# Value transposes moved from TensorE to a DMA block move plus a VectorE 32x32 transpose, and the feed-forward square sums taken by transpose and reduce

A Trainium2 kernel in raw Bass, reviewed for correctness before it was run.

## The reference

~~~python
import numpy as np
import jax
import jax.numpy as jnp
def _softmax(x, axis=-1):
    return jax.nn.softmax(x, axis=axis)
def _gelu(x):
    return jax.nn.gelu(x, approximate=True)
def _silu(x):
    return jax.nn.silu(x)
def _sigmoid(x):
    return jax.nn.sigmoid(x)
def _layernorm(x, axis=-1, eps=1e-05):
    m = jnp.mean(x, axis=axis, keepdims=True)
    v = jnp.var(x, axis=axis, keepdims=True)
    return (x - m) / jnp.sqrt(v + eps)
def _scatter_add(tgt, idx, src, axis=0):
    return tgt.at[idx].add(src)
def _segment_sum(src, seg, n):
    return jax.ops.segment_sum(src, seg, n)
kernel_name = 'mk_sandwich_d1_jaxref_r8_1482c4'
def setup_inputs(seed: int=0):
    np.random.seed(seed)
    _w = jnp.asarray
    def _L0_attn_setup():
        import jax, jax.numpy as jnp
        import numpy as np
        B, N, E = (2, 256, 256)
        H, D = (16, 128)
        BASE = 10000.0
        def rope(t, offset=0):
            d = t.shape[-1]
            pos = jnp.arange(t.shape[1], dtype=jnp.float32) + offset
            inv = BASE ** (-jnp.arange(0, d, 2, dtype=jnp.float32) / d)
            ang = pos[:, None] * inv[None, :]
            cos = jnp.cos(ang)[None, :, None, :]
            sin = jnp.sin(ang)[None, :, None, :]
            t1, t2 = (t[..., :d // 2], t[..., d // 2:])
            return jnp.concatenate([t1 * cos - t2 * sin, t2 * cos + t1 * sin], axis=-1)
        key = jax.random.key(seed)
        ks = jax.random.split(key, 6)
        s = lambda k, shape, fan: jax.random.normal(k, shape, jnp.float32) / np.sqrt(fan)
        return {'x': jax.random.normal(ks[0], (B, N, E), jnp.float32), 'Wq': s(ks[1], (H * D, E), E), 'Wkv': s(ks[2], (2 * D, E), E), 'Wkvh': s(ks[3], (2 * H, E), E), 'Wg': s(ks[4], (2 * H, E), E), 'Wout': s(ks[5], (E, H * D), H * D)}
    _L0_attn_in = _L0_attn_setup()
    def _L0_ffn_setup():
        import jax, jax.numpy as jnp
        import numpy as np
        GROUP_SIZE = 64
        def ternary_quant(w_fp32, g=GROUP_SIZE):
            w = w_fp32.astype(jnp.bfloat16)
            w_g = w.reshape(-1, g)
            scale = jnp.clip(jnp.mean(jnp.abs(w_g), axis=-1, keepdims=True), 1e-08, None)
            q = jnp.clip(jnp.round(w_g / scale), -1, 1)
            w_hat = (q * scale).reshape(w.shape)
            return w + jax.lax.stop_gradient(w_hat - w)
        def rms_norm(x):
            eps = jnp.finfo(x.dtype).eps.astype(jnp.float32)
            xf = x.astype(jnp.float32)
            inv = jax.lax.rsqrt(jnp.mean(xf * xf, axis=-1, keepdims=True) + eps)
            return (xf * inv).astype(x.dtype)
        key = jax.random.key(seed)
        k1, k2, k3 = jax.random.split(key, 3)
        B, S, D = (2, 256, 256)
        H = 4 * D
        x = jax.random.normal(k1, (B, S, D), dtype=jnp.float32).astype(jnp.bfloat16)
        w_gate_up = jax.random.normal(k2, (2 * H, D), dtype=jnp.float32) * 0.02
        w_proj = jax.random.normal(k3, (D, H), dtype=jnp.float32) * 0.02
        return {'x': x, 'w_gate_up': w_gate_up, 'w_proj': w_proj}
    _L0_ffn_in = _L0_ffn_setup()
    _d = {'L0_attn_x': _L0_attn_in['x'], 'L0_attn_Wq': _L0_attn_in['Wq'], 'L0_attn_Wkv': _L0_attn_in['Wkv'], 'L0_attn_Wkvh': _L0_attn_in['Wkvh'], 'L0_attn_Wg': _L0_attn_in['Wg'], 'L0_attn_Wout': _L0_attn_in['Wout'], 'L0_ffn_w_gate_up': _L0_ffn_in['w_gate_up'], 'L0_ffn_w_proj': _L0_ffn_in['w_proj']}
    _x0 = _d['L0_attn_x']
    _d['L0_attn_x'] = jax.random.normal(jax.random.fold_in(jax.random.key(seed), 1), (16, 256, 256), dtype=_x0.dtype)
    del _x0
    return _d
def reference(L0_attn_x, L0_attn_Wq, L0_attn_Wkv, L0_attn_Wkvh, L0_attn_Wg, L0_attn_Wout, L0_ffn_w_gate_up, L0_ffn_w_proj):
    def _L0_attn_ref(x, Wq, Wkv, Wkvh, Wg, Wout):
        import jax, jax.numpy as jnp
        import numpy as np
        B, N, E = (2, 256, 256)
        H, D = (16, 128)
        BASE = 10000.0
        def rope(t, offset=0):
            d = t.shape[-1]
            pos = jnp.arange(t.shape[1], dtype=jnp.float32) + offset
            inv = BASE ** (-jnp.arange(0, d, 2, dtype=jnp.float32) / d)
            ang = pos[:, None] * inv[None, :]
            cos = jnp.cos(ang)[None, :, None, :]
            sin = jnp.sin(ang)[None, :, None, :]
            t1, t2 = (t[..., :d // 2], t[..., d // 2:])
            return jnp.concatenate([t1 * cos - t2 * sin, t2 * cos + t1 * sin], axis=-1)
        b, n, _ = x.shape
        q = (x @ Wq.T).reshape(b, n, H, D)
        kv = x @ Wkv.T
        kv_head = x @ Wkvh.T
        g = x @ Wg.T
        log_f = jnp.concatenate([jnp.zeros((b, 1, 2 * H), jnp.float32), jax.nn.log_sigmoid(g)], axis=1)
        log_f_cumsum = jnp.cumsum(log_f, axis=1)[:, :-1]
        kv_head = kv_head * jnp.exp(log_f_cumsum)
        kv_head = jnp.cumsum(kv_head, axis=1)
        kp, vp = (kv[..., :D], kv[..., D:])
        kh, vh = (kv_head[..., :H], kv_head[..., H:])
        k = jnp.einsum('bnd,bnh->bnhd', kp, kh)
        v = jnp.einsum('bnd,bnh->bnhd', vp, vh)
        q = rope(q)
        k = rope(k)
        scale = 1.0 / np.sqrt(D)
        scores = jnp.einsum('bnhd,bmhd->bhnm', q, k) * scale
        mask = jnp.tril(jnp.ones((n, n), bool))
        scores = jnp.where(mask[None, None], scores, -jnp.inf)
        p = jax.nn.softmax(scores, axis=-1)
        o = jnp.einsum('bhnm,bmhd->bnhd', p, v).reshape(b, n, H * D)
        return o @ Wout.T
    def _L0_ffn_ref(x, w_gate_up, w_proj):
        import jax, jax.numpy as jnp
        import numpy as np
        GROUP_SIZE = 64
        def ternary_quant(w_fp32, g=GROUP_SIZE):
            w = w_fp32.astype(jnp.bfloat16)
            w_g = w.reshape(-1, g)
            scale = jnp.clip(jnp.mean(jnp.abs(w_g), axis=-1, keepdims=True), 1e-08, None)
            q = jnp.clip(jnp.round(w_g / scale), -1, 1)
            w_hat = (q * scale).reshape(w.shape)
            return w + jax.lax.stop_gradient(w_hat - w)
        def rms_norm(x):
            eps = jnp.finfo(x.dtype).eps.astype(jnp.float32)
            xf = x.astype(jnp.float32)
            inv = jax.lax.rsqrt(jnp.mean(xf * xf, axis=-1, keepdims=True) + eps)
            return (xf * inv).astype(x.dtype)
        wq_gu = ternary_quant(w_gate_up)
        gu = jnp.einsum('bsd,hd->bsh', x, wq_gu)
        gate, up = jnp.split(gu, 2, axis=-1)
        h = jax.nn.silu(gate) * up
        hn = rms_norm(h)
        wq_p = ternary_quant(w_proj)
        return jnp.einsum('bsh,dh->bsd', hn, wq_p)
    x = L0_attn_x
    x = x + _layernorm(_L0_attn_ref(_layernorm(x, axis=-1), L0_attn_Wq, L0_attn_Wkv, L0_attn_Wkvh, L0_attn_Wg, L0_attn_Wout), axis=-1)
    x = x + _layernorm(_L0_ffn_ref(_layernorm(x, axis=-1), L0_ffn_w_gate_up, L0_ffn_w_proj), axis=-1)
    return x
_drawn_inputs = setup_inputs
def setup_inputs(seed=0):
    import zlib
    import numpy as np
    out = dict(_drawn_inputs(seed))
    spreads = {}
    factors = {}
    for name, (base, spread) in spreads.items():
        noise = np.random.default_rng([zlib.crc32(name.encode()), seed]).standard_normal(out[name].shape)
        drawn = base * np.exp(spread * noise) if base else spread * noise
        out[name] = jnp.asarray(drawn.astype(out[name].dtype))
    for name, factor in factors.items():
        out[name] = (out[name] * factor).astype(out[name].dtype)
    return out
~~~

## The kernel before

This version passed the check below.

Parts that the change does not touch are left out, as marked.

~~~python
from contextlib import ExitStack
import numpy as np
import concourse.bass as bass
from concourse import mybir
F32 = mybir.dt.float32
F32R = mybir.dt.float32r
BF16 = mybir.dt.bfloat16
ACT = mybir.ActivationFunctionType
ALU = mybir.AluOpType
AX = mybir.AxisListType
P = 128
BATCH, N, E = 16, 256, 256
H, D = 16, 128
FF = 4 * E
GROUP = 64
LN_EPS = 1e-5
RMS_EPS = float(np.finfo(np.float32).eps)
ROPE_BASE = 10000.0
NT = N // P
ET = E // P
TILES = BATCH * NT
HP = 2
PAIRS = H // HP
STEPS = BATCH * PAIRS
FT = FF // P
MASKED = -1e30
ARENA = 15360
LAG = dict(project=0, cos=0, swap=0, key=0, rope=1, score=1, softmax=2, turn=3, value=4, out=5)
DRAIN = LAG["out"] + 3
VH_STEP = 1
FRONT = dict(move=-1, turn=0, split=0, split_lo=1, keys=1, gates=2, gates_one=2, key_swap=2, key_cos=3, key_sin=3, key_rope=4,
             decay_a=3, decay_b=4, coef=5, weigh=5, sum=5, store=6, made=5, taken=5, turned=6, values_hi=7, values_lo=7, vh=7)
AHEAD = dict(stats_a=3, stats_b=4, invert=5, norm_a=6, norm_b=6, move=7)
FIRST = dict(stats_a=0, stats_b=0, invert=0, norm_a=1, norm_b=1, turn=2, split=2, split_lo=3, keys=3, gates=4,
             gates_one=4, key_swap=4, key_cos=5, key_sin=6, key_rope=6, decay_a=5, decay_b=6, coef=6, weigh=6, sum=6,
             store=6, values=6, values_hi=7, values_lo=7, vh_late=7)
TAIL = dict(copy=5, stats=7, invert=9, norm_a=11, norm_b=12, add=14)
TAIL_LAST = dict(copy=5, stats=6, invert=6, norm_a=7, norm_b=7, add=7)
FLAG = dict(stats=0, norm=1, turn=1, up=2, sum=3, down=3, z=3, out=4)
FDRAIN = FLAG["out"]
FLEAD = 8
UNIT0 = dict(stats=-4, invert=-3, norm_a=-2, norm_b=-1, turn=0, split=0, split_lo=1, up=PAIRS + 1, multiply=PAIRS + 2)
FSTART = PAIRS + 1
FC = 2
WSTEP = dict(cast=5, sum=6, scale=7, above=9, below=10, decide=14, sign=16, change=17, finish=18, turn=23, copy=23,
             store_chunk=23, next_load=13)
CHUNKS = 6
ROUND = 2 * PAIRS
ROWS_STEP = 1
KH_LEAD = 2
PLACE_DVE = {PAIRS - 6: 0, PAIRS - 4: 1, PAIRS - 2: 2, PAIRS: 3}
PLACE_POOL = {PAIRS: 4, PAIRS + 1: 5}
def sandwich_kernel(nc, x, wq, wkv, wkvh, wg, wout, wgu, wproj, rope, out):
    ctx = ExitStack()
    with ctx:
        def sb(name, shape, dt=F32):
            return ctx.enter_context(nc.sbuf_tensor(name, shape, dt))
        def sem(name):
            return ctx.enter_context(nc.semaphore(name))
        X = sb("X", [P, TILES, E])
# ... lines 61 to 108 left out
        T = [carve(HP, 3 * P) for _ in range(2)]
# ... lines 110 to 131 left out
        QF = 4
# ... lines 133 to 170 left out
        ln1_minus, ln2_minus = small[:, 90:92], small[:, 92:94]
        ln1_bias, ln2_bias = small[:, 86:88], small[:, 88:90]
        x2_stat = small3[:, 0:12].rearrange("p (t a) -> p t a", a=6)
        x2_agg = small3[:, 12:16].rearrange("p (t a) -> p t a", a=2)
        x2_rstd = small3[:, 16:18]
        z_stat = small3[:, 18:30].rearrange("p (t a) -> p t a", a=6)
        z_agg = small3[:, 30:34].rearrange("p (t a) -> p t a", a=2)
        z_rstd = small3[:, 34:36]
        z_floor = [small3[:, 36 + 2 * i:38 + 2 * i] for i in range(2)]
        x2_minus, x2_bias = small3[:, 40:42], small3[:, 42:44]
        z_minus, z_bias = small3[:, 44:46], small3[:, 46:48]
        minus_one = small3[:, 48:50]
        rows_dram = nc.dram_tensor("w_rows", [CHUNKS + 1, P, FF], F32, kind="Internal").ap()
        tern_dram = nc.dram_tensor("w_tern_t", [CHUNKS, P, FF // 2], F32, kind="Internal").ap()
        kh_dram = nc.dram_tensor("kh_rows", [BATCH, H, N], F32, kind="Internal").ap()
        psum = ctx.enter_context(nc.psum_tensor("psum", [P, 8, 512], F32))
        bank = [psum[:, i, :] for i in range(8)]
        Q_BANK, O_BANK, Y_BANK, F_BANK = bank[0], bank[5], bank[6], bank[7]
        S_BANK, PT_BANK = bank[1:3], bank[3:5]
        Z_BANK = [bank[4], bank[6]]
        heads = lambda ap, n: ap.rearrange("p (h n) -> p h n", n=n)
        by_rows = lambda rows, t: rows.rearrange("p t e -> p (t e)").rearrange("p (b k t c) -> p t k b c", b=4, k=ET, t=NT)[:, t]
        by_blocks = lambda x_tile: x_tile.rearrange("p (k b c) -> p k b c", k=ET, b=4)
        moved_in = moved[:, :].rearrange("p (a g c) -> p g a c", a=4, c=P // 4)
        turned_out = F_BANK.rearrange("p (g q a) -> p g a q", a=4, q=P // 4)
# ... lines 196 to 199 left out
        w_in = {k: sem(f"w_in_{k}") for k in ("q0", "q1", "kv", "hg", "o")}
        w_turned, w_hi_done, w_lo_done = sem("w_turned"), sem("w_hi_done"), sem("w_lo_done")
        ln1_stats, ln1_aggr, ln1_eps, ln1_inv, ln1_biased, ln1_done = (
            sem(f"ln1_{k}") for k in ("stats", "aggr", "eps", "inv", "biased", "done"))
        xt_turned, xt_hi_done, xt_lo_done = sem("xt_turned"), sem("xt_hi_done"), sem("xt_lo_done")
        x_moved = sem("x_moved")
        kg_ready, k_swapped, k_cos_done, k_sin_done, k_ready = (
            sem(k) for k in ("kg_ready", "k_swapped", "k_cos_done", "k_sin_done", "k_ready"))
        gate_exp, gate_one, decay_done, coef_done, kvw_done, cum_done = (
            sem(k) for k in ("gate_exp", "gate_one", "decay_done", "coef_done", "kvw_done", "cum_done"))
        v_ready, v_hi_done, v_lo_done, vh_turned, vh_copied = (
            sem(k) for k in ("v_ready", "v_hi_done", "v_lo_done", "vh_turned", "vh_copied"))
        v_made, v_taken = sem("v_made"), sem("v_taken")
        kh_stored, kh_spread = sem("kh_stored"), sem("kh_spread")
        y_copied, ln2_stats, ln2_aggr, ln2_eps, ln2_inv, ln2_biased = (
            sem(k) for k in ("y_copied", "ln2_stats", "ln2_aggr", "ln2_eps", "ln2_inv", "ln2_biased"))
        ln2_done, x1_done = sem("ln2_done"), sem("x1_done")
        ln1_neg, ln2_neg = sem("ln1_neg"), sem("ln2_neg")
        last_lo_done = sem("last_lo_done")
        q_ready, q_swapped, q_cosined, q_sined, q_roped = (
            sem(k) for k in ("q_ready", "q_swapped", "q_cosined", "q_sined", "q_roped"))
        kh_in = [sem(f"kh_in{i}") for i in range(4)]
        k_scaled = sem("k_scaled")
        s_ready, s_max, p_exp, p_inv, p_ready = (
            sem(k) for k in ("s_ready", "s_max", "p_exp", "p_inv", "p_ready"))
        pt_ready, pt_hi_done, pt_lo_done, o_ready, o_hi_done, o_lo_done, y_added = (
            sem(k) for k in ("pt_ready", "pt_hi_done", "pt_lo_done", "o_ready", "o_hi_done", "o_lo_done", "y_added"))
        wt_rows, wt_in, wt_stored, wt_back = (sem(f"wt_{k}") for k in ("rows", "in", "stored", "back"))
        wt_cast, wt_summed, wt_scaled, wt_above, wt_compared, wt_decided, wt_signed, wt_changed, wt_done, wt_turned, wt_copied = (
            sem(f"wt_{k}") for k in ("cast", "summed", "scaled", "above", "compared", "decided", "signed", "changed", "done",
                                     "turned", "copied"))
        wgu_placed, wpr_placed = sem("wgu_placed"), sem("wpr_placed")
        x2_moved = sem("x2_moved")
        x2_stats, x2_aggr, x2_eps, x2_neg, x2_inv, x2_biased, x2_norm, x2_turned, x2_hi_done, x2_lo_done = (
            sem(f"x2_{k}") for k in ("stats", "aggr", "eps", "neg", "inv", "biased", "norm", "turned", "hi_done",
                                     "lo_done"))
        gate_ready, up_ready, gate_silu, h_ready, h_squared, ht_hi_done, ht_lo_done = (
            sem(k) for k in ("gate_ready", "up_ready", "gate_silu", "h_ready", "h_squared", "ht_hi_done", "ht_lo_done"))
        h_added, h_summed, sum_ready, z_floored, z_ready = (
            sem(k) for k in ("h_added", "h_summed", "sum_ready", "z_floored", "z_ready"))
        z_stats, z_aggr, z_eps, z_neg, z_inv, z_biased, z_norm, res_done = (
            sem(k) for k in ("z_stats", "z_aggr", "z_eps", "z_neg", "z_inv", "z_biased", "z_norm", "res_done"))
        tile_done = sem("tile_done")
        stored = [sem(f"stored{i}") for i in range(2)]
        block = ctx.enter_context(nc.Block())
        def at_least(eng, s, value):
            if not (isinstance(value, int) and value <= 0):
                eng.wait_ge(s, value)
        def pair_at(g0, s, lag):
            g = g0 + (s - lag)
            if isinstance(g0, int) and not 0 <= g < STEPS:
                return None
            return g, (s - lag) % PAIRS, s < lag
        def front_at(g0, s, stage):
            if g0 == 0 and FIRST.get(stage) == s:
                return PAIRS
# ... lines 256 to 310 left out
        LATER, LATER_STEPS = 2 + QF // 2, (4, 7, 11, 15, 17, 18)
        FIRST_BANK = S_BANK[1]
# ... lines 313 to 334 left out
        def _(sp):
# ... lines 336 to 374 left out
            def batch(g0, par, steps):
                for s in range(steps):
                    if isinstance(g0, int) and g0 == STEPS - PAIRS and s == 0:
                        sp.wait_ge(wt_in, 16 + 16 * CHUNKS)
                        sp.wait_ge(wt_stored, 16 + 16 * CHUNKS)
                        for c in range(CHUNKS):
                            sp.dma_start(w_final[c], tern_dram[c]).then_inc(wt_back, 16)
                    c0 = front_at(g0, s, "store")
                    if c0 is not None:
                        store_kh(c0, 1 - par)
                    if not is_first(g0, s) and not is_first(g0, s - 1):
                        spread_kh(g0, s + KH_LEAD)
                    c0 = front_at(g0, s, "move")
                    if c0 is not None:
                        sp.wait_ge(ln1_done, c0 + PAIRS)
                        at_least(sp, xt_turned, c0)
                        spread_blocks(xn, x_moved)
                    if isinstance(g0, int) and g0 == 0 and s >= ROWS_STEP and s < ROWS_STEP + CHUNKS:
                        c = min(1 + s - ROWS_STEP, CHUNKS - 1)
                        o, i_ = rows_dram[1 + s - ROWS_STEP], pr_rows[c - (CHUNKS - ET)] if c >= CHUNKS - ET else gu_rows[c]
                        if c < CHUNKS - ET:
                            o = o.rearrange("p (t e) -> p t e", e=E)
                        sp.dma_start(o, i_).then_inc(wt_rows, 16)
                    if isinstance(g0, int) and g0 == 0 and s == PAIRS - 1:
                        sp.wait_ge(w_turned, len(turns))
                        sp.dma_start(w_stage.rearrange("p (t e) -> p t e", e=E), gu_rows[0]).then_inc(wt_in, 16)
                        sp.dma_start(X[:, half:TILES, :], tile_rows[:, half:TILES, :]).then_inc(x_rest, 16)
                    c0 = chunk_at(g0, s, "next_load")
                    if c0 is not None:
                        rows = rows_flat[bass.ds(address(c0 * (P * FF // ROUND) + P * FF // 2), P * FF)]
                        sp.wait_ge(wt_rows, 16 * CHUNKS)
                        sp.dma_start(w_stage, rows.rearrange("(p f) -> p f", f=FF)).then_inc(wt_in, 16)
                    c0 = chunk_at(g0, s, "store_chunk")
                    if c0 is not None:
                        rows = tern_flat[bass.ds(address(c0 * (P * FF // 2 // ROUND) - P * FF // 4), P * FF // 2)]
                        sp.wait_ge(wt_copied, chunks_done(c0) + ROUND)
                        sp.dma_start(rows.rearrange("(p f) -> p f", f=FF // 2), w_turned_bf).then_inc(wt_stored, 16)
            store_kh(0, 0)
            for p in range(1, KH_LEAD + 2):
# ... lines 414 to 436 left out
        def _(pool):
            nc.gpsimd.memset(minus_half[:, :], -0.5).then_inc(zeroed, 1)
            nc.gpsimd.memset(ident[:, :], 0.0).then_inc(zeroed, 1)
            nc.gpsimd.memset(ident_bf[:, :], 0.0).then_inc(zeroed, 1)
            nc.gpsimd.memset(eps[:, :], LN_EPS).then_inc(zeroed, 1)
            nc.gpsimd.memset(mask[:, :], 0.0).then_inc(zeroed, 1)
            nc.gpsimd.memset(minus_one, -1.0).then_inc(zeroed, 1)
# ... lines 444 to 450 left out
            def invert_x(c0):
                pool.wait_ge(ln1_aggr, c0 + PAIRS)
                at_least(pool, ln1_done, c0)
                nc.gpsimd.tensor_tensor(ln1_rstd, ln1_agg[:, :, 1], eps[:, 0:1].to_broadcast([P, NT]), ALU.add)\
                    .then_inc(ln1_eps, PAIRS)
                nc.gpsimd.tensor_tensor(ln1_minus, ln1_agg[:, :, 0], minus_one, ALU.mult).then_inc(ln1_neg, PAIRS)
                pool.wait_ge(ln1_eps, c0 + PAIRS)
                nc.gpsimd.tensor_tensor(ln1_rstd, ln1_rstd, minus_half[:, 0:NT], ALU.pow).then_inc(ln1_inv, PAIRS)
                pool.wait_ge(ln1_inv, c0 + PAIRS)
                pool.wait_ge(ln1_neg, c0 + PAIRS)
                nc.gpsimd.tensor_tensor(ln1_bias, ln1_minus, ln1_rstd, ALU.mult).then_inc(ln1_biased, PAIRS)
            def key_sin(c0):
                pool.wait_ge(k_swapped, c0 + PAIRS)
                nc.gpsimd.tensor_tensor(k_swap, k_swap, sink, ALU.mult).then_inc(k_sin_done, PAIRS)
            def key_rope(c0, par):
                pool.wait_ge(k_sin_done, c0 + PAIRS)
                pool.wait_ge(k_cos_done, c0 + PAIRS)
                at_least(pool, k_scaled, c0 - PAIRS)
                nc.gpsimd.tensor_tensor(keys[par], k_cos, k_swap, ALU.add).then_inc(k_ready, PAIRS)
            def invert_y(c0):
                pool.wait_ge(ln2_aggr, c0 + PAIRS)
                nc.gpsimd.tensor_tensor(ln2_rstd, ln2_agg[:, :, 1], eps[:, 0:1].to_broadcast([P, NT]), ALU.add)\
                    .then_inc(ln2_eps, PAIRS)
                nc.gpsimd.tensor_tensor(ln2_minus, ln2_agg[:, :, 0], minus_one, ALU.mult).then_inc(ln2_neg, PAIRS)
                pool.wait_ge(ln2_eps, c0 + PAIRS)
                nc.gpsimd.tensor_tensor(ln2_rstd, ln2_rstd, minus_half[:, 0:NT], ALU.pow).then_inc(ln2_inv, PAIRS)
                pool.wait_ge(ln2_inv, c0 + PAIRS)
                pool.wait_ge(ln2_neg, c0 + PAIRS)
                nc.gpsimd.tensor_tensor(ln2_bias, ln2_minus, ln2_rstd, ALU.mult).then_inc(ln2_biased, PAIRS)
            def residual(c0):
                pool.wait_ge(ln2_done, c0 + 2 * PAIRS)
                xs = x_tiles(c0)
                nc.gpsimd.tensor_tensor(xs, xs, y_norm, ALU.add).then_inc(x1_done, PAIRS)
            def queries_sin(g0, s):
                at = pair_at(g0, s, LAG["rope"])
                if at:
                    g, p, _ = at
                    swap, spread = q_swap[p % 2], sinq.unsqueeze(1).to_broadcast([P, HP, N])
                    pool.wait_ge(q_swapped, g + 1)
                    nc.gpsimd.tensor_tensor(swap, swap, spread, ALU.mult).then_inc(q_sined, 1)
            def queries_add(g0, s):
                at = pair_at(g0, s, LAG["rope"])
                if at:
# ... lines 494 to 496 left out
                    at_least(pool, s_ready, (g - 2) * HP + HP)
                    nc.gpsimd.tensor_tensor(q_rot[p % 2], q_cos[p % 2], q_swap[p % 2], ALU.add).then_inc(q_roped, 1)
            def scale_keys(g0, par, s):
                at = pair_at(g0, s, LAG["key"])
# ... lines 501 to 636 left out
        def _(pe):
            def three_passes(o, pairs_hi_lo, start=True, stop=True, skip=False):
                passes = [ab for ah, al, bh, bl in pairs_hi_lo for ab in ((ah, bh), (ah, bl), (al, bh))]
                for i, (a, b) in enumerate(passes):
# ... lines 641 to 707 left out
            def project_values(c0, par):
# ... lines 709 to 711 left out
                for t in range(NT):
                    last = three_passes(b[:, t * D:(t + 1) * D], [
                        (xt_hi[par][:, k, t * P:(t + 1) * P], xt_lo[par][:, k, t * P:(t + 1) * P],
                         wkv_hi[:, k, D:2 * D], wkv_lo[:, k, D:2 * D]) for k in range(ET)])
                last.then_inc(v_ready, PAIRS)
            def make_values(c0, par):
                pe.wait_ge(cum_done, c0 + PAIRS)
                three_passes(F_BANK[:, 0:N], [(wkv_hi[:, k, D:2 * D], wkv_lo[:, k, D:2 * D], xt_hi[par][:, k, :],
                                               xt_lo[par][:, k, :]) for k in range(ET)]).then_inc(v_made, PAIRS)
            def turn_values(c0, par):
                pe.wait_ge(v_taken, c0 - PAIRS)
                for t in range(NT):
                    last = nc.tensor.transpose(F_BANK[:, N + t * 2 * H:N + (t + 1) * 2 * H],
                                               kv_cum[par][0:2 * H, t * P:(t + 1) * P], ident[0:2 * H, 0:2 * H])
                last.then_inc(vh_turned, PAIRS)
                for t in range(NT):
                    last = nc.tensor.transpose(F_BANK[:, t * D:(t + 1) * D], v_flat[:, t * P:(t + 1) * P], ident[:, :])
                last.then_inc(v_ready, PAIRS)
            def turn_vh(c0, par):
                pe.wait_ge(cum_done, c0 + PAIRS)
                pe.wait_ge(v_lo_done, c0 + PAIRS)
                for t in range(NT):
                    last = nc.tensor.transpose(F_BANK[:, t * 2 * H:(t + 1) * 2 * H], kv_cum[par][0:2 * H, t * P:(t + 1) * P],
                                               ident[0:2 * H, 0:2 * H])
                last.then_inc(vh_turned, PAIRS)
            def spread_first():
                pe.wait_ge(cum_done, PAIRS)
                for j in range(HP):
                    last = nc.tensor.matmul(S_BANK[0][:, j * N:(j + 1) * N], ident[0:2 * H, j:j + 1].to_broadcast([2 * H, P]),
                                            kv_cum[0][0:2 * H, :], start=True, stop=True, skip_group_check=True)
# ... lines 742 to 757 left out
            def score(g0, par, s):
                at = pair_at(g0, s, LAG["score"])
                if at:
# ... lines 761 to 766 left out
                    for j in range(HP):
# ... lines 768 to 771 left out
                        nc.tensor.matmul(sj[:, 2 * P:3 * P], q[:, j, 0:P], kt[:, j, 0:P], start=False, stop=True,
                                         skip_group_check=True).then_inc(s_ready, 1)
            def turn(g0, par, s):
                at = pair_at(g0, s, LAG["turn"])
                if at:
# ... lines 777 to 781 left out
                    for j in range(HP):
# ... lines 783 to 785 left out
                        nc.tensor.transpose(b[:, P:2 * P], tb[:, j, 0:P], ident[:, :])
                        nc.tensor.transpose(b[:, 2 * P:3 * P], tb[:, j, P:2 * P], ident[:, :]).then_inc(pt_ready, 1)
            def value(g0, par, s):
                at = pair_at(g0, s, LAG["value"])
                if at:
# ... lines 791 to 800 left out
                    three_passes(heads(O_BANK, N)[:, :, P:N], [(vh[:, 1, :], vl[:, 1, :], ph[:, second], pl[:, second])],
                                 start=False, skip=True).then_inc(o_ready, 1)
            def project_out(g0, par, s):
                at = pair_at(g0, s, LAG["out"])
# ... lines 805 to 850 left out
            def turn_x2(u, i):
                pe.wait_ge(x2_norm, u * NT + NT)
                at_least(pe, x2_lo_done, u)
                if u == 0:
                    pe.wait_ge(vh_copied, STEPS)
                for k in range(ET):
                    for t in range(NT):
                        last = nc.tensor.transpose(F_BANK[:, k * N + t * P:k * N + (t + 1) * P],
                                                   x2_rows(u, i)[:, t, k * P:(k + 1) * P], ident[:, :])
                last.then_inc(x2_turned, 1)
            def sum_tiles(u, i):
                pe.wait_ge(h_summed, u + 1)
                at_least(pe, z_floored, u)
                for t in range(NT):
                    last = nc.tensor.matmul(O_BANK[:, t:t + 1], squares[i][:, 0, t * P:(t + 1) * P], ones[:, :],
                                            start=t == 0, stop=True, skip_group_check=True)
                last.then_inc(sum_ready, 1)
            def down(u, i):
                for c in range(FT // FC):
                    if last_unit(u) and c == FT // FC - 1:
                        pe.wait_ge(last_lo_done, 1)
                    else:
                        pe.wait_ge(ht_lo_done, u * (FT // FC) + (c + 1))
                    if c == 0:
                        if isinstance(u, int) and u == 1:
                            pe.wait_ge(y_copied, STEPS)
                        at_least(pe, z_norm, (u - 1) * NT)
                    for t in range(NT):
                        parts = [(f, part[i]) for f in range(c * FC, (c + 1) * FC) for part in (ht_hi, ht_lo)]
                        for n, (f, part) in enumerate(parts):
                            last = nc.tensor.matmul(Z_BANK[i][:, t * E:(t + 1) * E], part[:, f, t * P:(t + 1) * P],
                                                    wpr_t[:, f, :], start=c == 0 and t == 0 and n == 0, stop=f == FT - 1,
                                                    skip_group_check=True)
                last.then_inc(z_ready, 1)
            def step(u0, s):
                at = unit_at(u0, s, FLAG["up"])
# ... lines 887 to 965 left out
        def _(act):
            def weight_hi(i):
                what, hi, _, b, _ = turns[i]
                o, view = turn_target(what, hi)
                act.wait_ge(w_turned, i + 1)
                nc.scalar.activation(o, view(bank[b]), ACT.Copy).then_inc(w_hi_done, 1)
            def norm_x(c0, tiles):
                xs = x_tiles(c0)
# ... lines 974 to 990 left out
            def swap_keys(c0):
                act.wait_ge(gate_one, c0 + PAIRS)
                at_least(act, k_ready, c0)
                nc.scalar.activation(k_swap[0:D // 2, :], F_BANK[D // 2:D, 0:N], ACT.Copy).then_inc(k_swapped, PAIRS // 2)
                nc.scalar.activation(k_swap[D // 2:D, :], F_BANK[0:D // 2, 0:N], ACT.Copy).then_inc(k_swapped, PAIRS // 2)
            def gates(c0):
                act.wait_ge(kg_ready, c0 + PAIRS)
                nc.scalar.activation(F_BANK[2 * H:4 * H, N:2 * N], F_BANK[2 * H:4 * H, N:2 * N], ACT.Exp, scale=-1.0)\
                    .then_inc(gate_exp, PAIRS)
            def values_hi(c0, par):
                act.wait_ge(v_ready, c0 + PAIRS)
                at_least(act, o_ready, c0 - PAIRS)
                nc.scalar.activation(vals_hi[par][:, :, :].rearrange("p t d -> p (t d)"),
                                     (F_BANK if c0 else FIRST_BANK)[:, 0:N], ACT.Copy)\
                    .then_inc(v_hi_done, PAIRS)
            def take_values(c0):
                act.wait_ge(v_made, c0 - PAIRS)
                at_least(act, v_ready, c0)
                nc.scalar.activation(v_flat, F_BANK[:, 0:N], ACT.Copy).then_inc(v_taken, PAIRS)
            def copy_y(c0):
                act.wait_ge(y_added, c0 + PAIRS)
                act.wait_ge(ln2_done, c0 + PAIRS)
                nc.scalar.activation(y_sb.rearrange("p t e -> p (t e)"), Y_BANK, ACT.Copy).then_inc(y_copied, PAIRS)
            def swap(g0, s):
                at = pair_at(g0, s, LAG["swap"])
                if at:
                    g, p, _ = at
                    half = D // 2
                    act.wait_ge(q_cosined, g + 1)
                    at_least(act, q_roped, g - 1)
                    flat = q_swap[p % 2].rearrange("p h n -> p (h n)")
                    nc.scalar.activation(flat[0:half, :], Q_BANK[half:D, :], ACT.Copy)
                    nc.scalar.activation(flat[half:D, :], Q_BANK[0:half, :], ACT.Copy).then_inc(q_swapped, 1)
            def exponent(g0, s):
                at = pair_at(g0, s, LAG["softmax"])
# ... lines 1026 to 1036 left out
            def split_pt(g0, par, s):
                at = pair_at(g0, s, LAG["turn"])
                if at:
# ... lines 1040 to 1044 left out
                    for j in range(HP):
# ... lines 1046 to 1048 left out
                        nc.scalar.activation(pt_hi[p % 2][:, HP * N + j * P:HP * N + (j + 1) * P], b[:, N:N + P], ACT.Copy,
                                             scale=vh[:, 1, h:h + 1]).then_inc(pt_hi_done, 1)
            def split_o(g0, s):
                at = pair_at(g0, s, LAG["value"])
                if at:
                    g, p, _ = at
                    act.wait_ge(o_ready, g + 1)
                    at_least(act, y_added, g - 1)
                    nc.scalar.activation(o_hi[p % 2].rearrange("p h n -> p (h n)"), O_BANK, ACT.Copy).then_inc(o_hi_done, 1)
            def weights_cast(g0, s):
                c0 = chunk_at(g0, s, "cast")
                if c0 is not None:
                    act.wait_ge(wt_in, chunks_done(c0))
                    at_least(act, wt_done, chunks_done(c0) - ROUND)
                    nc.scalar.activation(w_bf, w_stage, ACT.Copy).then_inc(wt_cast, ROUND)
            def weights_copy(g0, s):
                c0 = chunk_at(g0, s, "copy")
                if c0 is not None:
                    act.wait_ge(wt_turned, chunks_done(c0))
                    nc.scalar.activation(w_turned_bf.bitcast(BF16), F_BANK.bitcast(BF16), ACT.Copy).then_inc(wt_copied, ROUND)
            def first_silu(g0, s):
                if isinstance(g0, int) and g0 + s == STEPS + 1:
# ... lines 1071 to 1075 left out
            def high_hidden(u, i, c):
                tiles = slice(c * FC, (c + 1) * FC)
                act.wait_ge(h_ready, u * (FT // FC) + (c + 1))
                at_least(act, z_ready, u - 1)
                nc.scalar.activation(ht_hi[i][:, tiles, :], hid[i][:, tiles, :], ACT.Copy).then_inc(ht_hi_done, 1)
            def square_hidden(u, i, c):
                tiles = slice(c * FC, (c + 1) * FC)
                act.wait_ge(h_ready, u * (FT // FC) + (c + 1))
                at_least(act, sum_ready, u - 1)
                nc.scalar.activation(squares[i][:, tiles, :], hid[i][:, tiles, :], ACT.Square).then_inc(h_squared, 1)
            def norm_x2(u, i, tiles=range(NT)):
                act.wait_ge(x2_biased, u + 1)
# ... lines 1088 to 1203 left out
        def _(dve):
            nc.vector.memset(whg_hi[:, :, 4 * H:P].bitcast(F32), 0.0).then_inc(ln2_done, PAIRS)
            nc.vector.memset(whg_lo[:, :, 4 * H:P].bitcast(F32), 0.0).then_inc(x1_done, PAIRS)
            nc.vector.memset(small[:, 94:96], 0.0).then_inc(kh_in[0], 16)
            nc.vector.memset(ones[:, :], 1.0).then_inc(wt_copied, ROUND)
            nc.vector.memset(gate_mark, 0.0).then_inc(wt_stored, 16)
            def weight_lo(i):
# ... lines 1211 to 1240 left out
            def keys_cos(c0):
                dve.wait_ge(k_swapped, c0 + PAIRS)
                dve.wait_ge(gate_exp, c0 + PAIRS)
                at_least(dve, k_ready, c0)
                nc.vector.tensor_tensor(k_cos, F_BANK[:, 0:N], cosk, ALU.mult).then_inc(k_cos_done, PAIRS)
            def gates_one(c0):
                dve.wait_ge(gate_exp, c0 + PAIRS)
# ... lines 1248 to 1261 left out
            def coefs(c0):
                dve.wait_ge(decay_done, c0 + PAIRS)
                nc.vector.tensor_tensor_scan(coef[rows, :], ones[2 * H:4 * H, :].to_broadcast([2 * H, N]),
                                             decay_rows(c0), 1.0, ALU.mult, ALU.mult).then_inc(coef_done, PAIRS)
            def weigh_kv(c0):
                dve.wait_ge(coef_done, c0 + PAIRS)
                dve.wait_ge(k_swapped, c0 + PAIRS)
                nc.vector.tensor_tensor(F_BANK[rows, N + 1:2 * N], F_BANK[rows, N + 1:2 * N], coef[rows, 0:N - 1], ALU.mult)\
                    .then_inc(kvw_done, PAIRS)
            def sum_kv(c0, par):
                dve.wait_ge(kvw_done, c0 + PAIRS)
                at_least(dve, kh_stored, c0 * (16 // PAIRS) - 16)
                nc.vector.tensor_tensor_scan(kv_cum[par][rows, :], ones[rows, :].to_broadcast([2 * H, N]), F_BANK[rows, N:2 * N],
                                             0.0, ALU.mult, ALU.add)\
                    .then_inc(cum_done, PAIRS)
            def values_lo(c0, par):
                dve.wait_ge(v_hi_done, c0 + PAIRS)
                nc.vector.tensor_tensor(vals_lo[par][:, :, :].rearrange("p t d -> p (t d)"), (F_BANK if c0 else FIRST_BANK)[:, 0:N],
                                        vals_hi[par][:, :, :].rearrange("p t d -> p (t d)").bitcast(F32), ALU.subtract)\
                    .then_inc(v_lo_done, PAIRS)
            def copy_vh(c0, par):
                dve.wait_ge(vh_turned, c0 + PAIRS)
                dve.wait_ge(v_hi_done, c0 + PAIRS)
                at_least(dve, pt_hi_done, (c0 - PAIRS) * HP)
                first = N if c0 > PAIRS else 0
                nc.vector.tensor_copy(vh_col[par][:, :, :].rearrange("p t h -> p (t h)"), F_BANK[:, first:first + NT * 2 * H])\
                    .then_inc(vh_copied, PAIRS)
            def stats_y(c0):
# ... lines 1290 to 1301 left out
            def queries_cos(g0, s):
                at = pair_at(g0, s, LAG["cos"])
                if at:
# ... lines 1305 to 1307 left out
                    nc.vector.tensor_tensor(q_cos[p % 2], heads(Q_BANK, N), cosq.unsqueeze(1).to_broadcast([P, HP, N]),
                                            ALU.mult).then_inc(q_cosined, 1)
            def maxima(g0, s, j):
                at = pair_at(g0, s, LAG["score"])
# ... lines 1312 to 1387 left out
            def weights_finish(g0, s):
                c0 = chunk_at(g0, s, "finish")
                if c0 is not None:
                    dve.wait_ge(wt_changed, chunks_done(c0))
                    nc.vector.tensor_tensor(w_tern, w_bf, w_signs, ALU.add).then_inc(wt_done, ROUND)
            def place_up(g0, s):
                c = place_at(g0, s, PLACE_DVE)
# ... lines 1395 to 1400 left out
            def multiply(u, i, c):
# ... lines 1402 to 1406 left out
                nc.vector.tensor_tensor(hid[i][:, tiles, :].rearrange("p f n -> p (f n)"), sig[c % 2], bank[c % 2 * 2 + 1],
                                        ALU.mult).then_inc(h_ready, 1)
            def split_last(u, i, c):
                tiles = slice(c * FC, (c + 1) * FC)
# ... lines 1411 to 1413 left out
            def add_squares(u, i, c):
                a, b = (squares[i][:, k * FC:(k + 1) * FC, :] for k in (0, c))
                dve.wait_ge(h_squared, u * (FT // FC) + (c + 1))
                at_least(dve, h_added, u * 3 + (c - 1))
                nc.vector.tensor_tensor(a, a, b, ALU.add).then_inc(h_added, 1)
            def fold_squares(u, i):
                a, b = (squares[i][:, k, :] for k in range(FC))
                dve.wait_ge(h_added, u * 3 + 3)
                nc.vector.tensor_tensor(a, a, b, ALU.add).then_inc(h_summed, 1)
            def stats_x2(u):
                dve.wait_ge(x1_done, u * PAIRS + 2 * PAIRS)
                at_least(dve, x2_biased, u)
                for t in range(NT):
                    nc.vector.bn_stats(x2_stat[:, t, :], x_batch(u)[:, t, :]).then_inc(x2_stats, 1)
                dve.wait_ge(x2_stats, u * NT + NT)
                for t in range(NT):
                    nc.vector.bn_aggr(x2_agg[:, t, :], x2_stat[:, t, :]).then_inc(x2_aggr, 2)
            def sum_floor(u, i):
                dve.wait_ge(sum_ready, u + 1)
                at_least(dve, z_eps, u - 1)
                nc.vector.tensor_scalar(z_floor[i], O_BANK[:, 0:NT], LN_EPS / FF, LN_EPS * RMS_EPS, ALU.mult, ALU.add)\
                    .then_inc(z_floored, 1)
            def add_x(u, i, t):
                dve.wait_ge(z_norm, u * NT + t + 1)
                if t == 0:
                    dve.wait_ge(stored[i], (u - i) * 8)
                nc.vector.tensor_tensor(res[i][:, t, :], zn[i][:, t, :], x_batch(u)[:, t, :], ALU.add)\
                    .then_inc(tile_done if t < NT - 1 else res_done, 1)
            def stats_z(u, i):
                dve.wait_ge(z_ready, u + 1)
                at_least(dve, z_biased, u)
                for t in range(NT):
                    nc.vector.bn_stats(z_stat[:, t, :], Z_BANK[i][:, t * E:(t + 1) * E]).then_inc(z_stats, 1)
# ... lines 1447 to 1498 left out
                    if last_unit(at[0]):
                        split_last(*at, 3)
                    add_squares(*at, 2)
            def batch(g0, par, steps):
                if isinstance(g0, int) and g0 == 0:
                    dve.wait_ge(x_second, 16)
                for s in range(steps):
                    weights_sum(g0, s)
                    weights_below(g0, s)
                    weights_decide(g0, s)
                    weights_sign(g0, s)
                    weights_finish(g0, s)
                    c0 = front_at(g0, s, "turn")
                    if c0 is not None and c0 > PAIRS:
                        turn_x(c0)
                    c0 = front_at(g0, s, "split_lo")
                    if c0 is not None:
                        split_x(c0, 1 - par)
                    if first_unit_at(g0, s, "split_lo"):
                        split_x2(0, 0)
                    c0 = front_at(g0, s, "key_cos")
                    if c0 is not None:
                        keys_cos(c0)
                    for half, stage in enumerate(("decay_a", "decay_b")):
                        c0 = front_at(g0, s, stage)
# ... lines 1524 to 1615 left out
_INS = ["L0_attn_x", "L0_attn_Wq", "L0_attn_Wkv", "L0_attn_Wkvh", "L0_attn_Wg", "L0_attn_Wout", "L0_ffn_w_gate_up",
        "L0_ffn_w_proj"]
def kernel(**inputs):
# ... lines 1619 to 1623 left out
    args = [nc.dram_tensor(name, a.shape, F32, kind="ExternalInput").ap() for name, a in arrays.items()]
    out = nc.dram_tensor("out", (BATCH, N, E), F32, kind="ExternalOutput").ap()
# ... lines 1626 to 1628 left out
~~~

## The change

For every batch after the first two, the change takes the two 128x128 value transposes off TensorE. ScalarE writes `v_flat` grouped into blocks of 32 positions, four SP DMAs spread those blocks into `moved`, and one VectorE block transpose writes the values into `F_BANK[:, 0:N]`. `moved` is shared with the existing path for the normalised input, so new waits on `v_ready` and `v_moved` are added. In the feed-forward part, the matmuls against `ones` become two transposes into `O_BANK` followed by a VectorE reduction into `z_square`.

~~~diff
--- before.py
+++ after.py
@@ -28,9 +28,9 @@
 LAG = dict(project=0, cos=0, swap=0, key=0, rope=1, score=1, softmax=2, turn=3, value=4, out=5)
 DRAIN = LAG["out"] + 3
 VH_STEP = 1
 FRONT = dict(move=-1, turn=0, split=0, split_lo=1, keys=1, gates=2, gates_one=2, key_swap=2, key_cos=3, key_sin=3, key_rope=4,
-             decay_a=3, decay_b=4, coef=5, weigh=5, sum=5, store=6, made=5, taken=5, turned=6, values_hi=7, values_lo=7, vh=7)
+             decay_a=3, decay_b=4, coef=5, weigh=5, sum=5, store=6, made=5, taken=5, move_values=6, turned=6, fill_values=7, values_hi=7, values_lo=7, vh=7)
 AHEAD = dict(stats_a=3, stats_b=4, invert=5, norm_a=6, norm_b=6, move=7)
 FIRST = dict(stats_a=0, stats_b=0, invert=0, norm_a=1, norm_b=1, turn=2, split=2, split_lo=3, keys=3, gates=4,
              gates_one=4, key_swap=4, key_cos=5, key_sin=6, key_rope=6, decay_a=5, decay_b=6, coef=6, weigh=6, sum=6,
              store=6, values=6, values_hi=7, values_lo=7, vh_late=7)
@@ -179,8 +179,9 @@
         z_floor = [small3[:, 36 + 2 * i:38 + 2 * i] for i in range(2)]
         x2_minus, x2_bias = small3[:, 40:42], small3[:, 42:44]
         z_minus, z_bias = small3[:, 44:46], small3[:, 46:48]
         minus_one = small3[:, 48:50]
+        z_square = small3[:, 52:54]
         rows_dram = nc.dram_tensor("w_rows", [CHUNKS + 1, P, FF], F32, kind="Internal").ap()
         tern_dram = nc.dram_tensor("w_tern_t", [CHUNKS, P, FF // 2], F32, kind="Internal").ap()
         kh_dram = nc.dram_tensor("kh_rows", [BATCH, H, N], F32, kind="Internal").ap()
         psum = ctx.enter_context(nc.psum_tensor("psum", [P, 8, 512], F32))
@@ -208,9 +209,9 @@
         gate_exp, gate_one, decay_done, coef_done, kvw_done, cum_done = (
             sem(k) for k in ("gate_exp", "gate_one", "decay_done", "coef_done", "kvw_done", "cum_done"))
         v_ready, v_hi_done, v_lo_done, vh_turned, vh_copied = (
             sem(k) for k in ("v_ready", "v_hi_done", "v_lo_done", "vh_turned", "vh_copied"))
-        v_made, v_taken = sem("v_made"), sem("v_taken")
+        v_made, v_taken, v_moved = sem("v_made"), sem("v_taken"), sem("v_moved")
         kh_stored, kh_spread = sem("kh_stored"), sem("kh_spread")
         y_copied, ln2_stats, ln2_aggr, ln2_eps, ln2_inv, ln2_biased = (
             sem(k) for k in ("y_copied", "ln2_stats", "ln2_aggr", "ln2_eps", "ln2_inv", "ln2_biased"))
         ln2_done, x1_done = sem("ln2_done"), sem("x1_done")
@@ -234,10 +235,10 @@
             sem(f"x2_{k}") for k in ("stats", "aggr", "eps", "neg", "inv", "biased", "norm", "turned", "hi_done",
                                      "lo_done"))
         gate_ready, up_ready, gate_silu, h_ready, h_squared, ht_hi_done, ht_lo_done = (
             sem(k) for k in ("gate_ready", "up_ready", "gate_silu", "h_ready", "h_squared", "ht_hi_done", "ht_lo_done"))
-        h_added, h_summed, sum_ready, z_floored, z_ready = (
-            sem(k) for k in ("h_added", "h_summed", "sum_ready", "z_floored", "z_ready"))
+        h_added, h_summed, sum_ready, z_squares, z_floored, z_ready = (
+            sem(k) for k in ("h_added", "h_summed", "sum_ready", "z_squares", "z_floored", "z_ready"))
         z_stats, z_aggr, z_eps, z_neg, z_inv, z_biased, z_norm, res_done = (
             sem(k) for k in ("z_stats", "z_aggr", "z_eps", "z_neg", "z_inv", "z_biased", "z_norm", "res_done"))
         tile_done = sem("tile_done")
         stored = [sem(f"stored{i}") for i in range(2)]
@@ -387,9 +388,17 @@
                     c0 = front_at(g0, s, "move")
                     if c0 is not None:
                         sp.wait_ge(ln1_done, c0 + PAIRS)
                         at_least(sp, xt_turned, c0)
+                        at_least(sp, v_ready, c0 - PAIRS)
                         spread_blocks(xn, x_moved)
+                    c0 = front_at(g0, s, "move_values")
+                    if c0 is not None:
+                        sp.wait_ge(v_taken, c0 - PAIRS)
+                        at_least(sp, v_ready, c0)
+                        for b in range(4):
+                            sp.dma_start(moved[b * 32:(b + 1) * 32, 0:N].rearrange("q (a g) -> q a g", a=4),
+                                         v_flat[:, b * NT * 32:(b + 1) * NT * 32]).then_inc(v_moved, 16)
                     if isinstance(g0, int) and g0 == 0 and s >= ROWS_STEP and s < ROWS_STEP + CHUNKS:
                         c = min(1 + s - ROWS_STEP, CHUNKS - 1)
                         o, i_ = rows_dram[1 + s - ROWS_STEP], pr_rows[c - (CHUNKS - ET)] if c >= CHUNKS - ET else gu_rows[c]
                         if c < CHUNKS - ET:
@@ -723,11 +732,8 @@
                 for t in range(NT):
                     last = nc.tensor.transpose(F_BANK[:, N + t * 2 * H:N + (t + 1) * 2 * H],
                                                kv_cum[par][0:2 * H, t * P:(t + 1) * P], ident[0:2 * H, 0:2 * H])
                 last.then_inc(vh_turned, PAIRS)
-                for t in range(NT):
-                    last = nc.tensor.transpose(F_BANK[:, t * D:(t + 1) * D], v_flat[:, t * P:(t + 1) * P], ident[:, :])
-                last.then_inc(v_ready, PAIRS)
             def turn_vh(c0, par):
                 pe.wait_ge(cum_done, c0 + PAIRS)
                 pe.wait_ge(v_lo_done, c0 + PAIRS)
                 for t in range(NT):
@@ -859,12 +865,11 @@
                                                    x2_rows(u, i)[:, t, k * P:(k + 1) * P], ident[:, :])
                 last.then_inc(x2_turned, 1)
             def sum_tiles(u, i):
                 pe.wait_ge(h_summed, u + 1)
-                at_least(pe, z_floored, u)
+                at_least(pe, z_squares, u)
                 for t in range(NT):
-                    last = nc.tensor.matmul(O_BANK[:, t:t + 1], squares[i][:, 0, t * P:(t + 1) * P], ones[:, :],
-                                            start=t == 0, stop=True, skip_group_check=True)
+                    last = nc.tensor.transpose(O_BANK[:, t * P:(t + 1) * P], squares[i][:, 0, t * P:(t + 1) * P], ident[:, :])
                 last.then_inc(sum_ready, 1)
             def down(u, i):
                 for c in range(FT // FC):
                     if last_unit(u) and c == FT // FC - 1:
@@ -1005,9 +1010,11 @@
                     .then_inc(v_hi_done, PAIRS)
             def take_values(c0):
                 act.wait_ge(v_made, c0 - PAIRS)
                 at_least(act, v_ready, c0)
-                nc.scalar.activation(v_flat, F_BANK[:, 0:N], ACT.Copy).then_inc(v_taken, PAIRS)
+                nc.scalar.activation(v_flat.rearrange("p (b t c) -> p t b c", b=4, t=NT),
+                                     F_BANK[:, 0:N].rearrange("p (t b c) -> p t b c", t=NT, b=4), ACT.Copy)\
+                    .then_inc(v_taken, PAIRS)
             def copy_y(c0):
                 act.wait_ge(y_added, c0 + PAIRS)
                 act.wait_ge(ln2_done, c0 + PAIRS)
                 nc.scalar.activation(y_sb.rearrange("p t e -> p (t e)"), Y_BANK, ACT.Copy).then_inc(y_copied, PAIRS)
@@ -1273,8 +1280,13 @@
                 at_least(dve, kh_stored, c0 * (16 // PAIRS) - 16)
                 nc.vector.tensor_tensor_scan(kv_cum[par][rows, :], ones[rows, :].to_broadcast([2 * H, N]), F_BANK[rows, N:2 * N],
                                              0.0, ALU.mult, ALU.add)\
                     .then_inc(cum_done, PAIRS)
+            def fill_values(c0):
+                dve.wait_ge(v_moved, (c0 // PAIRS - 1) * 64)
+                dve.wait_ge(vh_turned, c0 + PAIRS)
+                nc.vector.transpose(F_BANK[:, 0:N].rearrange("p (t q a) -> p t a q", t=NT, a=4),
+                                    moved[:, 0:N].rearrange("p (a t c) -> p t a c", a=4, t=NT)).then_inc(v_ready, PAIRS)
             def values_lo(c0, par):
                 dve.wait_ge(v_hi_done, c0 + PAIRS)
                 nc.vector.tensor_tensor(vals_lo[par][:, :, :].rearrange("p t d -> p (t d)"), (F_BANK if c0 else FIRST_BANK)[:, 0:N],
                                         vals_hi[par][:, :, :].rearrange("p t d -> p (t d)").bitcast(F32), ALU.subtract)\
@@ -1430,9 +1442,11 @@
                     nc.vector.bn_aggr(x2_agg[:, t, :], x2_stat[:, t, :]).then_inc(x2_aggr, 2)
             def sum_floor(u, i):
                 dve.wait_ge(sum_ready, u + 1)
                 at_least(dve, z_eps, u - 1)
-                nc.vector.tensor_scalar(z_floor[i], O_BANK[:, 0:NT], LN_EPS / FF, LN_EPS * RMS_EPS, ALU.mult, ALU.add)\
+                nc.vector.tensor_reduce(z_square, heads(O_BANK[:, 0:NT * P], P), AX.X, ALU.add).then_inc(z_squares, 1)
+                dve.wait_ge(z_squares, u + 1)
+                nc.vector.tensor_scalar(z_floor[i], z_square, LN_EPS / FF, LN_EPS * RMS_EPS, ALU.mult, ALU.add)\
                     .then_inc(z_floored, 1)
             def add_x(u, i, t):
                 dve.wait_ge(z_norm, u * NT + t + 1)
                 if t == 0:
@@ -1507,8 +1521,11 @@
                     weights_below(g0, s)
                     weights_decide(g0, s)
                     weights_sign(g0, s)
                     weights_finish(g0, s)
+                    c0 = front_at(g0, s, "fill_values")
+                    if c0 is not None and c0 > PAIRS:
+                        fill_values(c0)
                     c0 = front_at(g0, s, "turn")
                     if c0 is not None and c0 > PAIRS:
                         turn_x(c0)
                     c0 = front_at(g0, s, "split_lo")
~~~

## The check

The check is the build for the chip, then a run in the instruction-level simulator with its race detector on. The run must end, and the outputs must be finite and agree with the reference within bounds. The ways it can end:

A. it passes
B. a data race: two accesses to the same memory (SBUF, PSUM or DRAM) that nothing orders, a PSUM bank conflict among them
C. a semaphore race: a wait that different increments can meet, or an increment or clear that is not ordered with a wait and can change what the wait sees
D. deadlock or hang: instructions wait on each other for ever, whether the build finds the cycle, the simulator stops, or the run times out
E. NaN or inf turns up in an output or on the way
F. wrong values: finite, but they differ from the reference by more than the check allows
G. a read of memory that was never written or still holds another tile's data, or an access out of bounds
H. the build refuses the kernel: no space, an operand or instruction that the hardware rules do not allow, or a check of the builder such as low-precision accumulation
I. the chip stops the program with an error

## The review, before the run

**1. `moved`, now shared by two streams in the batches (highest risk).**
- Writers in the batches: `spread_blocks(xn, x_moved)`, and the four new DMAs into `moved[b * 32:(b + 1) * 32, 0:N]`.
- Readers in the batches: `turn_x`, whose view `moved_in` spans all columns, and `fill_values`, which reads columns 0:N.

FRONT stages at loop base g0 serve c0 = g0+8. AHEAD stages must serve g0+16, because `move=7` feeds `turn=0` of the next base. Take g0 = 8:
- Step 6: SP issues `move_values` for c0 = 16, after v_ready ≥ 16.
- Step 7: VectorE runs `fill_values(16)`, which raises v_ready from 16 to 24.
- Step 7: SP runs `move` for c0 = 24. It waits for ln1_done ≥ 32, xt_turned ≥ 24 and `at_least(sp, v_ready, c0 - PAIRS)`, which is v_ready ≥ 16.

SP already saw v_ready ≥ 16 one step earlier, so the new wait adds nothing. The last reader of `moved` is `fill_values(16)`, and it is covered only by v_ready ≥ 24, that is `c0`. The neighbouring line `at_least(sp, xt_turned, c0)` uses the right count.

No other visible wait closes the gap:
- `ln1_done` comes from the input norm at step 6 and has no visible dependence on the fill.
- SP never waits on `v_moved`.
- Two DMAs from one queue are not ordered in their writes; the Trainium skill's DMA page requires a completion-semaphore wait.

The x spread can therefore overwrite `moved[:, 0:N]` while the value DMAs are still landing, or before VectorE reads it. This recurs in every steady batch.

**2. Views of the new transpose.**
- Input: `"p (a t c) -> p a t c"`, shape [128,4,2,32].
- Output: `"p (t q a) -> p t a q"`, shape [128,2,4,32].
- The existing pair `moved_in` / `turned_out` uses (g, a) on both sides.

The DMA puts V[4q+a, t·128+b·32+c] at partition b·32+q, column a·64+t·32+c. Block k=1 is read as (a=0, t=1) but written as (t=0, a=1), which misplaces values. A builder that compares shapes refuses this; otherwise the values are wrong. `p t a c` would be correct.

**3. `v_flat`.** `take_values` waits v_ready ≥ c0, which follows the previous fill, which itself waited for all four DMAs. Safe.

**4. `v_moved` counts.** Four DMAs of 16 give 64 per batch. The wait `(c0 // PAIRS - 1) * 64` is 64 at c0=16 and 128 at c0=24. `move_values` waits for the previous fill, so increments of two batches do not mix. Using `//` on a loop value is a small build doubt.

**5. `F_BANK`.** The fill waits for `vh_turned`, so TensorE has finished its transposes there. ScalarE's read is finished through `v_taken`, then `v_moved`. `values_hi` and `values_lo` follow through `v_ready` and `v_hi_done`. Safe in the code shown.

**6. Deadlock.** The fill at VectorE step 7 needs SP step 6 and TensorE step 6. These need ScalarE step 5 and VectorE step 5. No cycle found.

**7. `O_BANK` and `z_square`.**
- TensorE waits `z_squares` ≥ u before it overwrites the bank, and VectorE waits `sum_ready` before reading.
- The reduce-to-scalar dependence has its own wait, `dve.wait_ge(z_squares, u + 1)`.
- Rewriting `z_square` follows `stats_z`, whose `z_biased` wait should descend from the previous unit's `z_floored`.
- The reduction over 128 transposed columns equals the old product with `ones`.
- Columns 52:54 of `small3` depend on an allocation not shown.

**8. First batches.** `fill_values` is guarded by `c0 > PAIRS`. `move_values` has no guard and relies on `front_at` giving nothing for c0 = 8, as its neighbours `made` and `taken` appear to do.

Least trusted place: the `v_ready` wait in front of `spread_blocks(xn, x_moved)`, one batch short. The transpose views come next.

Chances: A 3%, B 55%, C 2%, D 2%, E 1%, F 15%, G 2%, H 19%, I 1%.

Forecast: B.

## The result

The version failed with a data race.

~~~text
RaceCondition: Single-core race (core 0)
WRITE(moved) without proper synchronization with prior op READ(moved) which is DVE instruction #298, but this WRITE is only synchronized with DVE instructions through #283. The current op is SDMA packets on HWDGE queue of SP (qSPDynamicHW) engines 0,1,2,3,4,5,6,7,8,9,10,11,12,13,14,15 (#46 on engine 0).
Prior Instruction I-16461 : DVE StreamTranspose out=[dt.float32@psum_set+3584:[[4096, 128], [128, 2], [1, 4], [4, 32]]] in=[dt.float32@moved_set:[[512, 128], [32, 2], [64, 4], [1, 32]]]  update:S[v_ready]+=8
Current Instruction I-127 :  SP DMACopy wait:S[v_ready]>=16 out=[dt.float32@moved_set:[[512, 32], [128, 4], [1, 128]]] in=[dt.float32@arena_set+8704:[[15360, 128], [1, 1], [1, 128]]] queue=qSPDynamicHW mode=Copy oob_is_err=True cce_op=AluOpType.bypass single_packet=False ant_dge_precooked=False  update:S[x_moved]+=16
~~~

## The repair

A later version passed the same check. Against the failing version:

~~~diff
--- before.py
+++ after.py
@@ -383,19 +383,19 @@
                     c0 = front_at(g0, s, "store")
                     if c0 is not None:
                         store_kh(c0, 1 - par)
                     if not is_first(g0, s) and not is_first(g0, s - 1):
                         spread_kh(g0, s + KH_LEAD)
                     c0 = front_at(g0, s, "move")
                     if c0 is not None:
                         sp.wait_ge(ln1_done, c0 + PAIRS)
                         at_least(sp, xt_turned, c0)
-                        at_least(sp, v_ready, c0 - PAIRS)
+                        at_least(sp, v_ready, c0)
                         spread_blocks(xn, x_moved)
                     c0 = front_at(g0, s, "move_values")
                     if c0 is not None:
                         sp.wait_ge(v_taken, c0 - PAIRS)
                         at_least(sp, v_ready, c0)
                         for b in range(4):
                             sp.dma_start(moved[b * 32:(b + 1) * 32, 0:N].rearrange("q (a g) -> q a g", a=4),
                                          v_flat[:, b * NT * 32:(b + 1) * NT * 32]).then_inc(v_moved, 16)
                     if isinstance(g0, int) and g0 == 0 and s >= ROWS_STEP and s < ROWS_STEP + CHUNKS:
~~~

## Why

The fault is one count in the SP code. In the batches the scratch buffer `moved` serves two streams. `spread_blocks(xn, x_moved)` fills it with the normalised input, and the four new DMAs of `move_values` put the values into `moved[:, 0:N]`. The last reader of the values is the transpose in `fill_values`. The input spread may start only when that transpose has finished, and the line meant to ensure this was `at_least(sp, v_ready, c0 - PAIRS)`.

Count `v_ready` with PAIRS = 8.
- The values of c0 = 0 and c0 = 8 come from `project_values`, and each adds 8, so the count reaches 16.
- From c0 = 16 on, `fill_values(c0)` adds 8 when its transpose completes. `fill_values(16)` therefore takes the count from 16 to 24.

The reported DMA waits on `S[v_ready]>=16` and updates `x_moved`, so it belongs to `spread_blocks`. With the wait written as `c0 - PAIRS`, that gives c0 = 24. Earlier in its stream SP had issued the value DMAs of c0 = 16, behind `at_least(sp, v_ready, c0)`, which is also 16. The wait before the spread was thus already met when those DMAs were issued, and it ordered nothing after them.

The reported prior read is a `StreamTranspose` that reads `moved_set` and updates `v_ready` by 8, which is `fill_values`. Before the spread of c0 = 24 the only fill is that of c0 = 16, and the one semaphore its transpose raises is `v_ready`, to 24. The tool says the same in its own terms: the transpose is DVE instruction #298, and the write is ordered only after those through #283. The bytes overlap. The reported DMA of the spread writes four runs of 128 columns in each of 32 partitions, all 512 columns, while the transpose reads columns 0 to 255 of all 128 partitions.

The other waits do not help. `ln1_done` follows the norm of the next input, and `xt_turned` ≥ 24 follows the turning of the input of c0 = 16; neither comes after the fill. SP never waits on `v_moved`.

The repair is one line: the wait becomes `at_least(sp, v_ready, c0)`. For c0 = 24 it asks for 24, which only the completed `fill_values(16)` gives. In general the last fill before the spread of c0 is that of c0 − 8, and it brings the count exactly to c0. The fill had itself waited for `v_moved`, four DMAs of 16 each, so the same line also orders the spread after the value DMAs' writes into `moved`. This is a cure, because the wait now names the last reader. It also asks for 16 instead of 8 at c0 = 16, where no fill has run; that is stricter than this hazard needs, and the passing run shows it causes no deadlock.

Nothing else differs between the failing and the passing version. The transpose views, the regrouped write of `v_flat`, the `v_moved` counts and the new `z_square` path are unchanged and have nothing to do with the fault.

The evidence does not settle which wait supplied the ordering through #283. Nor does it show whether the checker would next have named the overlap between the spread and the value DMAs. Later batches carry the same short count, but the run stopped at this report.

## On a chip

Yes: SP could start the input spread while VectorE had not yet read the values, or while the value DMAs were still landing, and the kernel could then use wrong values without any error; how often depends on timing, and no chip run is shown. This rests on the code's waits and on the Trainium skill's DMA page, which states that DMAs on one queue are not ordered in their writes and that only the full completion semaphore shows the data has landed.

## The review in hindsight

The review was right in letter and in cause. The deciding step was the count in item 1: `fill_values(16)` "raises v_ready from 16 to 24", while the spread for c0 = 24 waits only for 16, a value SP had already seen. It also named the correct bound, `c0`, which is the repair.

Item 2 has a real flaw. It quotes the input view as `"p (a t c) -> p a t c"`, but the code reads `moved[:, 0:N].rearrange("p (a t c) -> p t a c", a=4, t=NT)`. That is the very form the review then calls correct. The tool's operand agrees: steps 32, 64 and 1 with counts 2, 4 and 32 are t, a, c, in the same order as t, a, q on the output side. The views pass unchanged in the repaired version. The misquotation made a second suspect of a correct line and lent weight to F and H; comparing it with the diff would have closed that doubt.

## What to carry to other kernels

When a second stream starts to use a scratch buffer, write out the semaphore's value before and after the last reader, and check that the next writer waits for the value after it. A wait for a value of a semaphore that the same engine has already waited for earlier in its stream, with no clear or decrement of that semaphore in between, orders nothing new. Two DMAs on one queue do not order each other's writes either, so check that the wait covers the last reader, and that this reader itself waited for the earlier DMA's full completion count. Copy a layout string from the code exactly before judging it.
